# A change to a kernel

A Trainium2 kernel in Tile. Each change is traced through the code before it is run; then its result is given, and at the end why.

## The kernel

This version passes the check below. Parts that the changes do not touch are left out, as marked.

~~~python
from contextlib import ExitStack
import numpy as np
import concourse.bass as bass
import concourse.tile as tile
from concourse import mybir
from concourse._compat import with_exitstack
F32 = mybir.dt.float32
I32 = mybir.dt.int32
AF = mybir.ActivationFunctionType
ALU = mybir.AluOpType
AX = mybir.AxisListType
PSUM = bass.MemoryType.PSUM
DRAM = bass.MemoryType.DRAM
EngineType = mybir.EngineType
ORDERED = {EngineType.PE, EngineType.DVE, EngineType.Activation, EngineType.Pool, EngineType.SP}
P = 128
W = 256
HEADS = 4
DH = 32
NREL = 23
SCALE = DH ** -0.5
NEG = -1.0e30
NPAIR = 16
XC = 131
XW = 272
DEN_LOW, DEN_HIGH = 1.0e-24, 1.0e36
def host_constants():
# ... lines 28 to 41 left out
    hot = np.zeros((HEADS, 32, 64), np.float32)
# ... lines 43 to 53 left out
    for e in range(2):
        keep[:, 6 * e : 6 * e + 6, e, 0] = 1.0
        keep[:, 12:18, e, 0] = 1.0
        keep[:, 18 + e, e, 1] = 1.0
    sel = np.zeros((4, 32, P), np.float32)
    for ch in range(P):
        sel[:, ch % 8, ch] = 1.0
    return {
        "c_ident": ident,
        "c_sel": sel.reshape(P, P),
        "c_gavg": gavg,
        "c_kb": kb.reshape(P, 60),
        "c_flag": flag.reshape(2, 4 * NPAIR, 32),
        "c_hot": hot.reshape(P, 64),
        "c_keep": keep.reshape(P, 4),
    }
class Norms:
    def __init__(self, nc, glob, small, gavg, ns):
        self.nc, self.glob, self.small, self.gavg, self.ns = nc, glob, small, gavg, ns
    def new(self, name, tag):
        return self.glob.tile([P, self.ns * 4, 6], F32, tag=tag, name=name)
    def chunk(self, st, n, t):
        for c in range(t.shape[1] // 2):
            self.nc.vector.bn_stats(
                st[:, n + c, :], t[:, 2 * c : 2 * c + 2, :].rearrange("p a w -> p (a w)")
            )
    def group(self, st, ps_pool, name):
        nc, glob, small, gavg = self.nc, self.glob, self.small, self.gavg
        mv = small.tile([P, 2], F32, tag="mv", name=f"mv_{name}")
        nc.vector.bn_aggr(mv, st.rearrange("p n k -> p (n k)"))
        pm = ps_pool.tile([P, 512], F32, tag="pj", name=f"pm_{name}")
        nc.tensor.matmul(pm[:, 0:1], gavg, mv[:, 0:1], start=True, stop=True)
        mean = glob.tile([P, 1], F32, tag=f"mean_{name}", name=f"mean_{name}")
        nc.vector.tensor_copy(mean, pm[:, 0:1])
        d = small.tile([P, 1], F32, tag="d", name=f"d_{name}")
        nc.vector.tensor_sub(d, mv[:, 0:1], mean)
        q = small.tile([P, 1], F32, tag="q", name=f"q_{name}")
        nc.vector.tensor_mul(q, d, d)
        nc.vector.tensor_add(q, q, mv[:, 1:2])
        pv = ps_pool.tile([P, 512], F32, tag="pj", name=f"pv_{name}")
        nc.tensor.matmul(pv[:, 0:1], gavg, q, start=True, stop=True)
        v = small.tile([P, 1], F32, tag="v", name=f"v_{name}")
        nc.vector.tensor_scalar(v, pv[:, 0:1], 1e-5, None, ALU.add)
        sd = small.tile([P, 1], F32, tag="sd", name=f"sd_{name}")
        nc.scalar.activation(sd, v, AF.Sqrt)
        r0 = small.tile([P, 1], F32, tag="r0", name=f"r0_{name}")
# ... lines 100 to 103 left out
        rstd = glob.tile([P, 1], F32, tag=f"rstd_{name}", name=f"rstd_{name}")
        nc.vector.reciprocal(rstd, r0)
        return mean, rstd
def attention_fast(tc, io, x1_d, norm, st_x, st_y, tags, ends):
    nc = tc.nc
    x = io["x"]
    NB, _, H, _ = x.shape
    NS = H // 8
    NU = 2 * NB * NS
    with ExitStack() as l0:
        cst = l0.enter_context(tc.tile_pool(name="f_cst", bufs=1))
        ps_pj = l0.enter_context(tc.tile_pool(name="f_pj", bufs=4, space=PSUM))
        ps_s = l0.enter_context(tc.tile_pool(name="f_s", bufs=1, space=PSUM))
        def cload(name, src, shape):
            t = cst.tile(shape, F32, tag=f"f_{name}", name=f"f_{name}")
            nc.sync.dma_start(t, src)
            return t
        wqkvT = cload("wqkvT", io["w_qkvT"], [P, 3 * P])
        woT = cload("woT", io["w_outT"], [P, P])
        hot = cload("hot", io["c_hot"], [P, 64])
        keep = cload("keep", io["c_keep"], [P, 4])
        wq_s = cst.tile([P, P], F32, tag="f_wq_s", name="f_wq_s")
        nc.scalar.mul(wq_s, wqkvT[:, 0:P], SCALE)
        wkT = wqkvT[:, P : 2 * P]
        wvT = wqkvT[:, 2 * P : 3 * P]
        xn = [cst.tile([P, 2, 2, XC, 6], F32, tag=f"f_xn{i}", name=f"f_xn{i}") for i in range(2)]
        kt = [
            [cst.tile([P, 2, XC, 6], F32, tag=f"f_kt{r}{i}", name=f"f_kt{r}{i}") for i in range(2)]
            for r in range(2)
        ]
        vt = cst.tile([P, NPAIR, HEADS, 2, 33], F32, tag="f_vt", name="f_vt")
        sc = [ps_s.tile([P, 512], F32, tag=f"s{h}", name=f"f_s{h}") for h in range(HEADS)]
        xq = cst.tile([P, 4, 4, 4, 2 * NPAIR], F32, tag="f_xq", name="f_xq")
        wb = cst.tile([P, 4, 4, HEADS, 32], F32, tag="f_wb", name="f_wb")
        for i in range(2):
            nc.gpsimd.memset(xn[i], 0.0)
            for r in range(2):
                nc.gpsimd.memset(kt[r][i], 0.0)
        nc.gpsimd.memset(vt, 0.0)
        for c in range(2):
            nc.gpsimd.memset(vt[64 * c : 64 * c + 64, :, :, c, 32:33], 1.0)
        nc.gpsimd.memset(wb, 0.0)
        with ExitStack() as setup:
            sp = setup.enter_context(tc.tile_pool(name="f_setup", bufs=6))
            wq_nat = sp.tile([P, P], F32, tag="wq_nat", name="f_wq_nat", bufs=1)
            nc.sync.dma_start(wq_nat, io["w_q"])
            relT = sp.tile([P, 2 * NREL], F32, tag="relT", name="f_relT", bufs=1)
            nc.sync.dma_start(relT, io["relT"])
            g_rel = sp.tile([P, HEADS, 2 * NREL], F32, tag="g_rel", name="f_g_rel", bufs=1)
            for h in range(HEADS):
                pg = ps_pj.tile([P, 512], F32, tag="pj", name=f"f_pg_{h}")
# ... lines 155 to 168 left out
            for s in range(NS):
                t = sp.tile([P, 8, W], F32, tag="sx", name=f"f_sx_0_{s}")
                nc.sync.dma_start(t, x[0, :, 8 * s : 8 * s + 8, :])
                norm.chunk(st_x[0], 4 * s, t)
        rawp = l0.enter_context(tc.tile_pool(name="f_raw", bufs=4))
        x1p = l0.enter_context(tc.tile_pool(name="f_x1", bufs=2))
        wk = l0.enter_context(tc.tile_pool(name="f_wk", bufs=2))
        raws, norms, qs, cfs, pts, ots, rcs, ons, x1s = ({} for _ in range(9))
        def stats_chunk(b, c):
            t = rawp.tile([P, 4, W], F32, tag="sx", name=f"f_sx_{b}_{c}", bufs=2)
            nc.sync.dma_start(t, x[b, :, 4 * c : 4 * c + 4, :])
            norm.chunk(st_x[b], 2 * c, t)
        def load_rows(k):
            b, s = divmod(k, NS)
            t = rawp.tile([P, 10, W], F32, tag="raw", name=f"f_raw_{k}")
            n = min(10, H - 8 * s)
            nc.sync.dma_start(t[:, 0:n, :], x[b, :, 8 * s : 8 * s + n, :])
            raws[k] = t
        def normalise(k):
            b, s = divmod(k, NS)
            if s == 0:
                norms[b] = norm.group(st_x[b], ps_pj, f"x{b}")
                st_y[b] = norm.new(f"st_y{b}", tags[(2 * b + 2) % 3])
                if b + 1 < NB:
                    st_x[b + 1] = norm.new(f"st_x{b + 1}", tags[(2 * b + 1) % 3])
            mean, rstd = norms[b]
            cur, prev = xn[k % 2], xn[(k + 1) % 2]
            cells = cur.rearrange("p r c j i -> p (r c) j i")
            if s == 0:
                nc.gpsimd.memset(cells[:, :, :, 0:1], 0.0)
                lo = 0
            else:
                nc.gpsimd.tensor_copy(
                    cells[:, :, :, 0:2], prev.rearrange("p r c j i -> p (r c) j i")[:, :, :, 4:6]
                )
                lo = 1
            hi = min(10, H - 8 * s) // 2
            rows = raws[k].rearrange("p (i r) (j c) -> p c r j i", r=2, c=2)
            for c in range(2):
                nc.vector.tensor_scalar(
                    cur[:, :, c, 1:129, 1 + lo : 1 + hi], rows[:, c, :, :, lo:hi], mean, rstd,
                    ALU.subtract, ALU.mult,
                )
            if hi < 5:
                nc.gpsimd.memset(cells[:, :, :, 1 + hi : 6], 0.0)
        def by_place(k, columns):
            cells = xn[k % 2].rearrange("p r c j i -> p (r c) j i")[:, :, 1:129, 1:5]
            for t2 in columns:
                nc.gpsimd.tensor_copy(xq[:, t2], cells.rearrange("p a (m b) i -> p b i a m", b=4)[:, t2])
        def old_keys(u):
            k, r = divmod(u, 2)
            if k % NS > 0:
                nc.gpsimd.tensor_copy(kt[r][k % 2][:, :, :, 0:2], kt[r][(k + 1) % 2][:, :, :, 4:6])
        def keys(u):
            k, r = divmod(u, 2)
            s = k % NS
            cur, xt = kt[r][k % 2], xn[k % 2]
            def part(c, lo, hi):
                n = hi - lo
                pk = ps_pj.tile([P, 512], F32, tag="pj", name=f"f_pk_{u}_{c}_{lo}")
                nc.tensor.matmul(
                    pk[:, : n * P], wkT, xt[:, r, c, 1:129, lo:hi], start=True, stop=True
                )
                nc.scalar.copy(
                    cur[:, c, 1:129, lo:hi], pk[:, : n * P].rearrange("p (j i) -> p j i", i=n)
                )
            parts = [(c, 0, 2) for c in range(2)] if s == 0 else []
            return [lambda p=p: part(*p) for p in parts + [(c, 2, 6) for c in range(2)]]
        def queries(u):
            k, r = divmod(u, 2)
            q = wk.tile([P, 2, 512], F32, tag="q", name=f"f_q_{u}")
            qs[u] = q
            def part(c):
                pq = ps_pj.tile([P, 512], F32, tag="pj", name=f"f_pq_{u}_{c}")
                nc.tensor.matmul(
                    pq, wq_s, xn[k % 2][:, r, c, 1:129, 1:5], start=True, stop=True
                )
                nc.scalar.copy(q[:, c, :], pq)
            return [lambda c=c: part(c) for c in range(2)]
        def coefficients(k, t2):
            if t2 == 0:
                cfs[k] = wk.tile([P, 4, NPAIR, 2, 4, 4], F32, tag="cf", name=f"f_cf_{k}")
            cf = cfs[k].rearrange("p a n e b t -> p e b t (a n)")
            bank = []
            def part(t1):
                if t1 == 0:
                    bank.append(ps_pj.tile([P, 512], F32, tag="pj", name=f"f_pa_{k}_{t2}"))
                pa = bank[0]
                nc.tensor.matmul(
                    pa[:, P * t1 : P * t1 + P], wb[:, t2, t1].rearrange("p h x -> p (h x)"),
                    xq[:, t2, t1].rearrange("p a m -> p (a m)"), start=True, stop=True,
                )
                if t1 == 3:
                    by_e = pa.rearrange("p (t m e) -> p e t m", t=4, e=2)
                    nc.scalar.activation(
                        cf[:, 0, t2], by_e[:, 0], AF.Identity, bias=keep[:, 1:2], scale=keep[:, 0:1]
                    )
                    nc.vector.tensor_scalar(
                        cf[:, 1, t2], by_e[:, 1], keep[:, 2:3], keep[:, 3:4], ALU.mult, ALU.add
                    )
            return [lambda t=t: part(t) for t in range(4)]
        def values(u, j):
            k, r = divmod(u, 2)
            xt = xn[k % 2].rearrange("p r c j i -> p r c (j i)")
            bank = []
            def part(n):
                if n == 0:
                    bank.append(ps_pj.tile([P, 512], F32, tag="pj", name=f"f_pv_{u}_{j}"))
                pv = bank[0]
                for c in range(2):
                    o = 48 * (4 * j + n)
                    nc.tensor.matmul(
                        pv[64 * c : 64 * c + 64, P * n : P * n + P], xt[:, r, c, o : o + 64], wvT,
                        start=True, stop=True,
                    )
                if n == 3:
                    for c in range(2):
                        rows = slice(64 * c, 64 * c + 64)
                        (nc.vector.tensor_copy if c else nc.scalar.copy)(
                            vt[rows, 4 * j : 4 * j + 4, :, c, 0:32],
                            pv[rows].rearrange("p (n h d) -> p n h d", n=4, h=HEADS),
                        )
            return [lambda n=n: part(n) for n in range(4)]
        def biases(u):
            k, r = divmod(u, 2)
            for h in range(HEADS):
                rows = slice(32 * h, 32 * h + 32)
                for c in range(2):
                    nc.tensor.matmul(
                        sc[h][64 * c : 64 * c + 64, :], hot[rows, :],
                        cfs[k].rearrange("p a n e b t -> p a (n e b t)")[rows, 2 * r + c],
                        start=True, stop=False, skip_group_check=True,
                    )
        def scores(u, half):
            k, r = divmod(u, 2)
            keys_k = kt[r][k % 2].rearrange("p c j i -> p c (j i)")
            for n in range(8 * half, 8 * half + 8):
                for h in range(HEADS):
                    rows = slice(32 * h, 32 * h + 32)
                    for c in range(2):
                        nc.tensor.matmul(
                            sc[h][64 * c : 64 * c + 64, 32 * n : 32 * n + 32],
                            keys_k[rows, c, 48 * n : 48 * n + 64], qs[u][rows, c, 32 * n : 32 * n + 32],
                            start=False, stop=n == NPAIR - 1, skip_group_check=True,
                        )
            if half:
                pts[u] = wk.tile([P, HEADS, 512], F32, tag="p", name=f"f_p_{u}", bufs=1)
                for h in range(HEADS):
                    nc.scalar.activation(pts[u][:, h], sc[h], AF.Exp)
        def attend(u):
            p = pts.pop(u)
            ons[0] = on = wk.tile([P, 2, NPAIR, 32], F32, tag="on", name=f"f_on_{u}", bufs=1)
            k, r = divmod(u, 2)
            if r == 0:
                rcs[0] = wk.tile([P, 2, NPAIR, 2, 1], F32, tag="rc", name=f"f_rc_{k}")
            for lo, hi in ((0, 6), (6, 11), (11, NPAIR)):
                bank = ps_pj.tile([P, 512], F32, tag="pj", name=f"f_o_{u}_{lo}")
                po = bank[:, 0 : 66 * (hi - lo)].rearrange("p (n c d) -> p n c d", c=2, d=33)
                for n in range(lo, hi):
                    for h in range(HEADS):
                        nc.tensor.matmul(
                            po[32 * h : 32 * h + 32, n - lo], p[:, h, 32 * n : 32 * n + 32],
                            vt[:, n, h], start=True, stop=True,
                        )
                rc = rcs[0][:, r, lo:hi]
                nc.vector.reciprocal(rc, po[:, :, :, 32:33])
                nc.vector.tensor_tensor(
                    on[:, :, lo:hi].rearrange("p c n d -> p n c d"), po[:, :, :, 0:32],
                    rc.to_broadcast([P, hi - lo, 2, 32]), ALU.mult,
                )
        def turn(u):
            k, r = divmod(u, 2)
            on = ons[0]
            for c in range(2):
                ot = wk.tile([P, 512], F32, tag=f"ot{c}", name=f"f_ot_{u}_{c}", bufs=1)
                nc.vector.transpose(ot, on[:, c].rearrange("p n d -> p (n d)"))
                ots[u, c] = ot
            if r == 1:
                flat = rcs[0].rearrange("p a b c d -> p (a b c d)")
                ok = wk.tile([P, 4 * NPAIR], F32, tag="ok", name=f"f_ok_{k}")
                nc.vector.tensor_scalar(ok, flat, 1.0 / DEN_HIGH, None, ALU.is_ge)
                nc.vector.scalar_tensor_tensor(ok, flat, 1.0 / DEN_LOW, ok, ALU.is_le, ALU.mult)
                nc.vector.tensor_reduce(ends[:, k : k + 1], ok, AX.X, ALU.min)
        def project(u):
            k, r = divmod(u, 2)
            b, s = divmod(k, NS)
            x1s[u] = x1 = x1p.tile([P, 4, W], F32, tag="x1", name=f"f_x1_{u}")
            for c in range(2):
                py = ps_pj.tile([P, 512], F32, tag="pj", name=f"f_py_{u}_{c}")
                nc.tensor.matmul(py, woT, ots.pop((u, c)), start=True, stop=True)
                nc.vector.tensor_tensor(
                    x1[:, :, c:W:2], py.rearrange("p (m t) -> p t m", t=4), raws[k][:, r:8:2, c:W:2],
                    ALU.add,
                )
            nc.sync.dma_start(x1_d[b][s][:, r:8:2, :], x1)
            if r == 1:
                del raws[k]
        def result_stats(u):
            k, r = divmod(u, 2)
            norm.chunk(st_y[k // NS], 4 * (k % NS) + 2 * r, x1s.pop(u))
        def emit(parts):
            for f in parts:
                f()
        load_rows(0)
        load_rows(1)
        with tc.manual_schedule(engines=ORDERED):
            normalise(0)
            by_place(0, range(4))
            emit(keys(0) + queries(0))
            for t2 in range(4):
                emit(coefficients(0, t2))
            for u in range(NU + 1):
                k, r = divmod(u, 2)
                b, s = divmod(k, NS)
                if u == NU:
                    project(u - 1)
                    result_stats(u - 1)
                    break
                later, more = u + 1 < NU, k + 1 < NB * NS
                if r == 0:
                    if k + 2 < NB * NS:
                        load_rows(k + 2)
                    if more:
                        normalise(k + 1)
                if more:
                    by_place(k + 1, (2 * r, 2 * r + 1))
                if later:
                    old_keys(u + 1)
                biases(u)
                scores(u, 0)
                for j in range(4):
                    emit(values(u, j))
                scores(u, 1)
                if b + 1 < NB and s + 1 < NS:
                    stats_chunk(b + 1, 2 * s + r)
                    if u < 2:
                        stats_chunk(b + 1, 2 * NS - 2 + u)
                if later:
                    emit(keys(u + 1))
                if u > 0:
                    project(u - 1)
                attend(u)
                if more:
                    emit(coefficients(k + 1, 2 * r) + coefficients(k + 1, 2 * r + 1))
                turn(u)
                if u > 0:
                    result_stats(u - 1)
                if later:
                    emit(queries(u + 1))
                del qs[u]
def convolutions_fast(tc, io, x1_d, norm, st_y, out):
    nc = tc.nc
    NB, _, H, _ = io["x"].shape
    NS = H // 8
    with ExitStack() as l1:
        cst = l1.enter_context(tc.tile_pool(name="f_l1c", bufs=1))
        rawp = l1.enter_context(tc.tile_pool(name="f_raw1", bufs=4))
        tp = l1.enter_context(tc.tile_pool(name="f_t1", bufs=2))
        wk = l1.enter_context(tc.tile_pool(name="f_wk1", bufs=2))
        ps_pj = l1.enter_context(tc.tile_pool(name="f_ps_pj1", bufs=1, space=PSUM))
        ps_a = l1.enter_context(tc.tile_pool(name="f_ps_a", bufs=2, space=PSUM))
        ps_g = l1.enter_context(tc.tile_pool(name="f_ps_g", bufs=1, space=PSUM))
        ps_b = l1.enter_context(tc.tile_pool(name="f_ps_b", bufs=1, space=PSUM))
        w1 = cst.tile([P, 5, P], F32, tag="w1", name="w1")
        nc.sync.dma_start(w1, io["w1T"])
        w3 = cst.tile([P, 3], F32, tag="w3", name="w3")
        nc.sync.dma_start(w3, io["w3"])
        w4 = cst.tile([P, 3, 32], F32, tag="w4", name="w4")
        nc.sync.dma_start(w4, io["w4g"])
        sel = cst.tile([P, P], F32, tag="sel", name="sel")
        nc.sync.dma_start(sel, io["c_sel"])
        w1s = cst.tile([P, 2, P], F32, tag="w1s", name="w1s")
        nc.vector.tensor_add(w1s[:, 0], w1[:, 4], w1[:, 3])
        nc.vector.tensor_add(w1s[:, 1], w1[:, 2], w1[:, 1])
        xn = [cst.tile([P, 12, 260], F32, tag=f"xm{i}", name=f"xm{i}") for i in range(2)]
# ... lines 444 to 446 left out
        def load_rows1(b, s):
            if s == 0:
                pre = rawp.tile([P, 8, W], F32, tag="raw", name=f"raw1_{b}_pre")
                nc.sync.dma_start(pre[:, 5:8, :], x1_d[b][0][:, 0:3, :])
                raws[b, -1] = pre
            t = rawp.tile([P, 8, W], F32, tag="raw", name=f"raw1_{b}_{s}")
            nc.sync.dma_start(t[:, 0:5, :], x1_d[b][s][:, 3:8, :])
            if s + 1 < NS:
                nc.sync.dma_start(t[:, 5:8, :], x1_d[b][s + 1][:, 0:3, :])
            raws[b, s] = t
# ... lines 457 to 473 left out
        def start_strip(k):
            b, s = divmod(k, NS)
            if s == 0:
                norms[b] = norm.group(st_y[b], ps_pj, f"y{b}")
            load_rows1(b, s)
            normalise1(b, s, k, *norms[b])
        start_strip(0)
        for k in range(NB * NS):
            b, s = divmod(k, NS)
            xt = xn[k % 2]
            t1 = tp.tile([P, 10, W], F32, tag="t1", name=f"t1_{k}")
            if s == 0:
                nc.gpsimd.memset(t1[:, 0:1, :], 0.0)
                pa = ps_a.tile([P, 512], F32, tag="a", name=f"a_{k}_first")
# ... lines 488 to 498 left out
            sm = tp.tile([P, 6, W], F32, tag="sm", name=f"sm_{k}")
# ... lines 500 to 507 left out
            p0 = wk.tile([P, 4, W], F32, tag="p0", name=f"p0_{k}")
            p1 = tp.tile([P, 5, W], F32, tag="p1", name=f"p1_{k}")
            def taps(name, out, n, terms):
                pa = ps_a.tile([P, 512], F32, tag="a", name=f"a_{k}_{name}")
                for i, (w, rows) in enumerate(terms):
                    nc.tensor.matmul(
                        pa[:, : n * W], w, rows, start=i == 0, stop=i == len(terms) - 1
                    )
                if out is not None:
                    nc.scalar.copy(out.rearrange("p r w -> p (r w)"), pa[:, : n * W])
                return pa
            def rows(j, n=2):
                return xt[:, j : j + 2 * n - 1 : 2, 2 : 2 + W]
            if s == 0:
# ... lines 522 to 548 left out
            pg = ps_g.tile([P, 512], F32, tag="g", name=f"g_{k}")
# ... lines 550 to 556 left out
            t4 = wk.tile([P, 512], F32, tag="t4", name=f"t4_{k}")
            nc.scalar.copy(t4, pg)
            t3 = wk.tile([P, 8, W], F32, tag="t3", name=f"t3_{k}")
# ... lines 560 to 564 left out
            y = wk.tile([P, 8, W], F32, tag="y", name=f"y_{k}")
            for j in range(4):
                pb = ps_b.tile([P, 512], F32, tag=f"b{j}", name=f"b_{k}_{j}")
# ... lines 568 to 580 left out
def kernel_body(tc, io, out):
    nc = tc.nc
    NB, _, H, _ = io["x"].shape
    NS = H // 8
    with ExitStack() as ctx:
        glob = ctx.enter_context(tc.tile_pool(name="f_glob", bufs=1))
        dram = ctx.enter_context(tc.tile_pool(name="f_dram", bufs=1, space=DRAM))
        small = ctx.enter_context(tc.tile_pool(name="f_small", bufs=4))
        gavg = glob.tile([P, P], F32, tag="f_gavg", name="f_gavg")
        nc.sync.dma_start(gavg, io["c_gavg"])
        x1_d = [
            [dram.tile([P, 8, W], F32, tag=f"f_x1_{b}_{s}", name=f"f_x1_{b}_{s}") for s in range(NS)]
# ... lines 593 to 597 left out
        ends = glob.tile([P, NB * NS], F32, tag="f_ends", name="f_ends")
# ... lines 599 to 604 left out
def in_range(tc, glob, ends):
    nc = tc.nc
    with ExitStack() as ctx:
        sp = ctx.enter_context(tc.tile_pool(name="f_range", bufs=1))
        ps = ctx.enter_context(tc.tile_pool(name="f_range_ps", bufs=1, space=PSUM))
        both = sp.tile([P, 1], F32, tag="both", name="both")
        nc.vector.tensor_reduce(both, ends, AX.X, ALU.min)
        ones = sp.tile([P, 1], F32, tag="ones", name="ones")
        nc.vector.memset(ones, 1.0)
        total = ps.tile([P, 512], F32, tag="total", name="total")
        nc.tensor.matmul(total[0:1, 0:1], both, ones, start=True, stop=True)
        good = glob.tile([1, 1], I32, tag="good", name="good")
# ... lines 617 to 619 left out
def tile_halo_attention_then_conv(ctx: ExitStack, tc: tile.TileContext, io, out):
    nc = tc.nc
    x = io["x"]
    NB, _, H, _ = x.shape
    NS = H // 8
    glob = ctx.enter_context(tc.tile_pool(name="glob", bufs=1))
    dram = ctx.enter_context(tc.tile_pool(name="dram", bufs=1, space=DRAM))
    small = ctx.enter_context(tc.tile_pool(name="small", bufs=4))
    def load(name, src, shape):
        t = glob.tile(shape, F32, tag=name, name=name)
        nc.sync.dma_start(t, src)
        return t
    ident = load("ident", io["c_ident"], [P, P])
    gavg = load("gavg", io["c_gavg"], [P, P])
    x1_d = [
        [dram.tile([P, 8, W], F32, tag=f"x1_{b}_{s}", name=f"x1_{b}_{s}") for s in range(NS)]
        for b in range(NB)
    ]
    def new_stats(name, tag):
        return glob.tile([P, NS * 4, 6], F32, tag=tag, name=name)
    def chunk_stats(st, n, t):
        for c in range(t.shape[1] // 2):
            nc.vector.bn_stats(st[:, n + c, :], t[:, 2 * c : 2 * c + 2, :].rearrange("p a w -> p (a w)"))
    def group_norm(st, ps_pool, name):
        mv = small.tile([P, 2], F32, tag="mv", name=f"mv_{name}")
        nc.vector.bn_aggr(mv, st.rearrange("p n k -> p (n k)"))
        pm = ps_pool.tile([P, 512], F32, tag="pj", name=f"pm_{name}")
        nc.tensor.matmul(pm[:, 0:1], gavg, mv[:, 0:1], start=True, stop=True)
        mean = glob.tile([P, 1], F32, tag=f"mean_{name}", name=f"mean_{name}")
        nc.vector.tensor_copy(mean, pm[:, 0:1])
        d = small.tile([P, 1], F32, tag="d", name=f"d_{name}")
        nc.vector.tensor_sub(d, mv[:, 0:1], mean)
        q = small.tile([P, 1], F32, tag="q", name=f"q_{name}")
        nc.vector.tensor_mul(q, d, d)
        nc.vector.tensor_add(q, q, mv[:, 1:2])
        pv = ps_pool.tile([P, 512], F32, tag="pj", name=f"pv_{name}")
        nc.tensor.matmul(pv[:, 0:1], gavg, q, start=True, stop=True)
        v = small.tile([P, 1], F32, tag="v", name=f"v_{name}")
        nc.vector.tensor_scalar(v, pv[:, 0:1], 1e-5, None, ALU.add)
        sd = small.tile([P, 1], F32, tag="sd", name=f"sd_{name}")
        nc.scalar.activation(sd, v, AF.Sqrt)
        r0 = small.tile([P, 1], F32, tag="r0", name=f"r0_{name}")
# ... lines 662 to 665 left out
        rstd = glob.tile([P, 1], F32, tag=f"rstd_{name}", name=f"rstd_{name}")
# ... lines 667 to 669 left out
    with ExitStack() as l0:
        cst = l0.enter_context(tc.tile_pool(name="l0c", bufs=1))
        ps_pj = l0.enter_context(tc.tile_pool(name="ps_pj", bufs=3, space=PSUM))
        ps_s = l0.enter_context(tc.tile_pool(name="ps_s", bufs=2, space=PSUM))
        ps_t = l0.enter_context(tc.tile_pool(name="ps_t", bufs=1, space=PSUM))
        ps_o = l0.enter_context(tc.tile_pool(name="ps_o", bufs=1, space=PSUM))
        def cload(name, src, shape):
            t = cst.tile(shape, F32, tag=name, name=name)
            nc.sync.dma_start(t, src)
            return t
# ... lines 680 to 682 left out
        wq_s = cst.tile([P, P], F32, tag="wq_s", name="wq_s")
# ... lines 684 to 686 left out
        wb = cst.tile([P, 4, 8, HEADS, 32], F32, tag="wb", name="wb")
        xn = [cst.tile([P, 12, XW], F32, tag=f"xn{i}", name=f"xn{i}") for i in range(2)]
        kt = [cst.tile([P, 4, 6, 130], F32, tag=f"kt{i}", name=f"kt{i}") for i in range(2)]
        qbd = [cst.tile([P, NPAIR, HEADS, 4, 8], F32, tag=f"qbd{i}", name=f"qbd{i}") for i in range(2)]
        abd = cst.tile([P, 4, NPAIR, HEADS, 4, 8], F32, tag="abd", name="abd")
        xu = [cst.tile([P, NPAIR, 6, 10], F32, tag=f"xu{i}", name=f"xu{i}") for i in range(2)]
        pt = [cst.tile([P, 8, 64], F32, tag=f"pt{i}", name=f"pt{i}") for i in range(3)]
        vt = [cst.tile([P, 4, HEADS, 33], F32, tag=f"vt{i}", name=f"vt{i}") for i in range(3)]
# ... lines 695 to 707 left out
        sp = setup.enter_context(tc.tile_pool(name="setup", bufs=1))
        wq_nat = sp.tile([P, P], F32, tag="wq_nat", name="wq_nat")
        nc.sync.dma_start(wq_nat, io["w_q"])
        relT = sp.tile([P, 2 * NREL], F32, tag="relT", name="relT")
        nc.sync.dma_start(relT, io["relT"])
        g_rel = sp.tile([P, HEADS, 2 * NREL], F32, tag="g_rel", name="g_rel")
        for h in range(HEADS):
            pg = ps_pj.tile([P, 512], F32, tag="pj", name=f"pg_{h}")
# ... lines 716 to 730 left out
        for s in range(NS):
            t = sp.tile([P, 8, W], F32, tag="sx", name=f"sx_0_{s}", bufs=6)
# ... lines 733 to 735 left out
        rawp = l0.enter_context(tc.tile_pool(name="raw", bufs=3))
        x1p = l0.enter_context(tc.tile_pool(name="x1", bufs=3))
        wk = l0.enter_context(tc.tile_pool(name="wk", bufs=2))
        def stats_chunk(b, c):
            t = rawp.tile([P, 4, W], F32, tag="sx", name=f"sx_{b}_{c}", bufs=2)
            nc.sync.dma_start(t, x[b, :, 4 * c : 4 * c + 4, :])
            chunk_stats(st_x[b], 2 * c, t)
        raws = {}
        def load_rows(b, s):
            if s == 0:
                pre = rawp.tile([P, 2, W], F32, tag="pre", name=f"raw_{b}_pre", bufs=1)
                nc.sync.dma_start(pre, x[b, :, 0:2, :])
                raws[b, -1] = pre
            t = rawp.tile([P, 8, W], F32, tag="raw", name=f"raw_{b}_{s}")
            n = min(8, H - 8 * s - 2)
            nc.sync.dma_start(t[:, 0:n, :], x[b, :, 8 * s + 2 : 8 * s + 2 + n, :])
            raws[b, s] = t
        def normalise(b, s, k, mean, rstd):
            cur, prev = xn[k % 2], xn[(k + 1) % 2]
            if s == 0:
                nc.gpsimd.memset(cur[:, 0:2, :], 0.0)
                nc.vector.tensor_scalar(
                    cur[:, 2:4, 2 : 2 + W], raws[b, -1], mean, rstd, ALU.subtract, ALU.mult
                )
            else:
                nc.gpsimd.tensor_copy(cur[:, 0:4, 0:260], prev[:, 8:12, 0:260])
            n = min(8, H - 8 * s - 2)
            nc.vector.tensor_scalar(
                cur[:, 4 : 4 + n, 2 : 2 + W], raws[b, s][:, 0:n, :], mean, rstd, ALU.subtract, ALU.mult
            )
            if n < 8:
                nc.gpsimd.memset(cur[:, 4 + n : 12, :], 0.0)
        def keys(b, s, k):
            cur, prev = kt[k % 2], kt[(k + 1) % 2]
            xt = xn[k % 2]
            if s > 0:
                nc.gpsimd.tensor_copy(cur[:, :, 0:2, :], prev[:, :, 4:6, :])
            for ab in range(4):
                r, c = ab // 2, ab % 2
                for lo, hi in ((0, 2), (2, 6)) if s == 0 else ((2, 6),):
                    n = hi - lo
                    pk = ps_pj.tile([P, 512], F32, tag="pj", name=f"pk_{k}_{ab}_{lo}")
                    nc.tensor.matmul(
                        pk[:, : n * P], wkT, xt[:, 2 * lo + r : 2 * hi : 2, 2 + c : 2 + W : 2],
                        start=True, stop=True,
                    )
                    nc.scalar.copy(
                        cur[:, ab, lo:hi, 1:129], pk[:, : n * P].rearrange("p (r c) -> p r c", c=P)
                    )
        def unfold(k, ab):
            r, c = ab // 2, ab % 2
            xv = xn[k % 2].rearrange("p r (k c) -> p k r c", c=16)
            nc.gpsimd.tensor_copy(xu[ab % 2][:, :, :, 0:8], xv[:, 0:NPAIR, r : r + 11 : 2, c : c + 15 : 2])
            nc.gpsimd.tensor_copy(xu[ab % 2][:, :, :, 8:10], xv[:, 1 : NPAIR + 1, r : r + 11 : 2, c : c + 3 : 2])
        def biases(k):
            xv = xn[k % 2].rearrange("p r (k c) -> p r c k", c=16)
            for t1 in range(4):
                pa = ps_pj.tile([P, 512], F32, tag="pj", name=f"pa_{k}_{t1}")
                for v in range(8):
                    col = 2 + 8 * (v // 4) + 2 * (v % 4)
                    c, k0 = col % 16, col // 16
                    nc.tensor.matmul(
                        pa[:, 64 * v : 64 * v + 64],
                        wb[:, t1, v].rearrange("p h r -> p (h r)"),
                        xv[:, 2 + 2 * t1 : 4 + 2 * t1, c : c + 2, k0 : k0 + NPAIR],
                        start=True, stop=True,
                    )
                for h in range(HEADS):
                    nc.scalar.copy(
                        abd[32 * h : 32 * h + 16, :, :, h, t1, :].rearrange("p k n v -> p (k n) v"),
                        pa[32 * h : 32 * h + 16, :].rearrange("p (v m) -> p m v", v=8),
                    )
        def queries(k, ab):
            r, c = ab // 2, ab % 2
            pq = ps_pj.tile([P, 512], F32, tag="pj", name=f"pq_{k}_{ab}")
            nc.tensor.matmul(
                pq, wq_s, xn[k % 2][:, 2 + r : 10 : 2, 2 + c : 2 + W : 2], start=True, stop=True
            )
            for h in range(HEADS):
                nc.scalar.copy(
                    qbd[ab % 2][32 * h : 32 * h + 32, :, h].rearrange("p n t v -> p t n v"),
                    pq[32 * h : 32 * h + 32, :].rearrange("p (t n v) -> p t n v", t=4, v=8),
                )
        def values(i):
            k, g = divmod(i, 8)
            ab, half = divmod(g, 2)
            pv = ps_pj.tile([P, 512], F32, tag="pj", name=f"pv_{i}")
            for j in range(8):
                r0 = 64 * (j % 2)
                nc.tensor.matmul(
                    pv[r0 : r0 + 60, P * (j // 2) : P * (j // 2) + P],
                    xu[ab % 2][:, 8 * half + j].rearrange("p r c -> p (r c)"), wvT, start=True, stop=True,
                )
            for r0 in (0, 64):
                (nc.vector.tensor_copy if r0 else nc.scalar.copy)(
                    vt[i % 3][r0 : r0 + 60, :, :, 0:32],
                    pv[r0 : r0 + 60, :].rearrange("p (j h d) -> p j h d", j=4, h=HEADS),
                )
        def scores(i):
            k, g = divmod(i, 8)
            ab, half = divmod(g, 2)
            ps = ps_s.tile([P, 8, 64], F32, tag="s", name=f"s_{i}")
            for j in range(8):
                c0 = 8 * (8 * half + j)
                dst = ps[:, j, 0:60]
                nc.tensor.matmul(
                    dst, qbd[ab % 2][:, 8 * half + j].rearrange("p h t v -> p (h t v)"),
                    kt[k % 2][:, ab, :, c0 : c0 + 10], start=True, stop=False,
                )
                nc.tensor.matmul(
                    dst, abd[:, ab, 8 * half + j].rearrange("p h t v -> p (h t v)"), kb,
                    start=False, stop=True,
                )
            mx = wk.tile([P, 8, 1], F32, tag="mx", name=f"mx_{i}")
            nc.vector.tensor_reduce(mx, ps[:, :, 0:60], AX.X, ALU.max)
            p = pt[i % 3]
            nc.vector.tensor_tensor(p[:, :, 0:60], ps[:, :, 0:60], mx.to_broadcast([P, 8, 60]), ALU.subtract)
            nc.scalar.activation(p[:, :, 0:60], p[:, :, 0:60], AF.Exp)
        pts = {}
        def transposes(i):
            p = pt[i % 3]
            pp = ps_t.tile([P, 4, P], F32, tag="t", name=f"t_{i}")
            for j in range(4):
                nc.tensor.transpose(pp[:, j, :], p[:, 2 * j : 2 * j + 2, :].rearrange("p a b -> p (a b)"), ident)
            t = wk.tile([P, 4, P], F32, tag="ptT", name=f"ptT_{i}")
            if i % 2:
                nc.scalar.copy(t, pp)
            else:
                nc.vector.tensor_copy(t, pp)
            pts[i] = t
        po = {}
        def attend(i):
            half = i % 2
            if half == 0:
                for par in range(2):
                    po[par] = ps_o.tile([P, 8, 33], F32, tag=f"o{par}", name=f"o_{i}_{par}")
            t = pts.pop(i)
            v = vt[i % 3]
            for j in range(4):
                for par in range(2):
                    r0 = 64 * par
                    for h in range(HEADS):
                        nc.tensor.matmul(
                            po[par][32 * h : 32 * h + 32, 4 * half + j, :],
                            t[r0 : r0 + 60, j, 32 * h : 32 * h + 32],
                            v[r0 : r0 + 60, j, h, :],
                            start=True, stop=True,
                        )
        ots = {}
        def head_outputs(i):
            on = wk.tile([P, 8, 2, 32], F32, tag="on", name=f"on_{i}", bufs=1)
            for par in range(2):
                rc = wk.tile([P, 8, 1], F32, tag="rc", name=f"rc_{i}_{par}")
                nc.vector.reciprocal(rc, po[par][:, :, 32:33])
                nc.vector.tensor_tensor(
                    on[:, :, par, :], po[par][:, :, 0:32], rc.to_broadcast([P, 8, 32]), ALU.mult
                )
            ot = wk.tile([P, 512], F32, tag="ot", name=f"ot_{i}")
            nc.vector.transpose(ot, on.rearrange("p a b d -> p (a b d)"))
            ots[i] = ot
        x1s = {}
        def project(i, b, s):
            k, g = divmod(i, 8)
            ab = g // 2
            r, c = ab // 2, ab % 2
            if c == 0:
                x1s[0] = x1p.tile([P, 4, W], F32, tag="x1", name=f"x1_{k}_{r}")
            x1 = x1s[0]
            ot = ots.pop(i)
            py = ps_pj.tile([P, 512], F32, tag="pj", name=f"py_{i}")
            nc.tensor.matmul(
                py, woT, ot.rearrange("p (n t q) -> p t n q", n=NPAIR, t=4), start=True, stop=True
            )
            pr = py.rearrange("p (t c) -> p t c", t=4)
            above = raws[b, s - 1] if s == 0 else raws[b, s - 1][:, 6:8, :]
            nc.vector.tensor_tensor(x1[:, 0, c:W:2], pr[:, 0, :], above[:, r, c:W:2], ALU.add)
            nc.vector.tensor_tensor(
                x1[:, 1:4, c:W:2], pr[:, 1:4, :], raws[b, s][:, r:6:2, c:W:2], ALU.add
            )
            if c == 1:
                nc.gpsimd.dma_start(x1_d[b][s][:, r:8:2, :], x1)
                chunk_stats(st_y[b], 4 * s + 2 * r, x1)
            if ab == 3:
                del raws[b, s - 1]
        norms = {}
        def prepare(k):
            b, s = divmod(k, NS)
            if s == 0:
                norms[b] = group_norm(st_x[b], ps_pj, f"x{b}")
                st_y[b] = new_stats(f"st_y{b}", f"st{(2 * b + 2) % 3}")
                if b + 1 < NB:
                    st_x[b + 1] = new_stats(f"st_x{b + 1}", f"st{(2 * b + 1) % 3}")
            normalise(b, s, k, *norms[b])
            keys(b, s, k)
# ... lines 930 to 960 left out
    with ExitStack() as l1:
        cst = l1.enter_context(tc.tile_pool(name="l1c", bufs=1))
        rawp = l1.enter_context(tc.tile_pool(name="raw1", bufs=4))
        tp = l1.enter_context(tc.tile_pool(name="t1", bufs=2))
        wk = l1.enter_context(tc.tile_pool(name="wk1", bufs=2))
        ps_pj = l1.enter_context(tc.tile_pool(name="ps_pj1", bufs=1, space=PSUM))
        ps_a = l1.enter_context(tc.tile_pool(name="ps_a", bufs=3, space=PSUM))
        ps_b = l1.enter_context(tc.tile_pool(name="ps_b", bufs=3, space=PSUM))
        w1 = cst.tile([P, 5, P], F32, tag="w1", name="w1")
        nc.sync.dma_start(w1, io["w1T"])
        w3 = cst.tile([P, 3], F32, tag="w3", name="w3")
        nc.sync.dma_start(w3, io["w3"])
        w4 = cst.tile([P, 3, P], F32, tag="w4", name="w4")
        nc.sync.dma_start(w4, io["w4"])
        xn = [cst.tile([P, 12, 260], F32, tag=f"xm{i}", name=f"xm{i}") for i in range(2)]
# ... lines 976 to 978 left out
        def load_rows1(b, s):
            if s == 0:
                pre = rawp.tile([P, 8, W], F32, tag="raw", name=f"raw1_{b}_pre")
                nc.sync.dma_start(pre[:, 5:8, :], x1_d[b][0][:, 0:3, :])
                raws[b, -1] = pre
            t = rawp.tile([P, 8, W], F32, tag="raw", name=f"raw1_{b}_{s}")
            nc.sync.dma_start(t[:, 0:5, :], x1_d[b][s][:, 3:8, :])
            if s + 1 < NS:
                nc.sync.dma_start(t[:, 5:8, :], x1_d[b][s + 1][:, 0:3, :])
            raws[b, s] = t
# ... lines 989 to 1005 left out
        def start_strip(k):
            b, s = divmod(k, NS)
            if s == 0:
                norms[b] = group_norm(st_y[b], ps_pj, f"y{b}")
            load_rows1(b, s)
            normalise1(b, s, k, *norms[b])
        start_strip(0)
        for k in range(NB * NS):
            b, s = divmod(k, NS)
            xt = xn[k % 2]
            t1 = tp.tile([P, 10, W], F32, tag="t1", name=f"t1_{k}")
            if s == 0:
                nc.gpsimd.memset(t1[:, 0:1, :], 0.0)
                pa = ps_a.tile([P, 512], F32, tag="a", name=f"a_{k}_first")
# ... lines 1020 to 1030 left out
            for j in (2, 4, 6, 8):
                n = 1 if j == 8 and s + 1 == NS else 2
                pa = ps_a.tile([P, 512], F32, tag="a", name=f"a_{k}_{j}")
# ... lines 1034 to 1039 left out
            t3 = wk.tile([P, 8, W], F32, tag="t3", name=f"t3_{k}")
# ... lines 1041 to 1045 left out
            y = wk.tile([P, 8, W], F32, tag="y", name=f"y_{k}")
            for j in range(0, 8, 2):
                pb = ps_b.tile([P, 512], F32, tag="b", name=f"b_{k}_{j}")
# ... lines 1049 to 1063 left out
def lay_out(inputs):
# ... lines 1065 to 1070 left out
    return {
# ... lines 1072 to 1075 left out
        "relT": c(np.tile(rel, (HEADS, 1))),
        "w1T": c(np.asarray(inputs["L1_conv_w1"])[:, :, :, 0].transpose(1, 2, 0)),
        "w3": c(np.asarray(inputs["L1_conv_w3"])[:, 0, :, 0]),
        "w4": c(np.tile(w4, (1, 1, P // w4.shape[-1]))),
# ... lines 1080 to 1082 left out
def kernel(**inputs):
# ... lines 1084 to 1087 left out
    io = {
        n: nc.dram_tensor(f"in_{n}", a.shape, mybir.dt.from_np(a.dtype), kind="ExternalInput").ap()
        for n, a in arrays.items()
    }
    out = nc.dram_tensor("out", arrays["x"].shape, F32, kind="ExternalOutput").ap()
# ... lines 1093 to 1097 left out
~~~

## The check

Each version is built for the chip and then run in the instruction-level simulator with its race detector on. The run must end, and the outputs must be finite and agree with the reference within bounds. A version can fail by a data race, a semaphore race, a deadlock, NaN or inf, wrong values, a read of memory that it has not written, or a refusal by the build. The simulator fills memory that was never written with NaN and refuses most reads of bytes that still belong to an earlier tile. Tile gives a tile its slot at its first write; tiles of one tag take their slots in the order in which the code first writes them, while other ready work may be reordered; a deadlock over slots is found when the kernel is built. The race detector takes semaphore waits and drains, with what follows from them, as order. Queue order serves between TensorE's matmuls and transposes, except in the row-tile case below; on another engine it does not order a compute instruction's write after an earlier compute instruction's read, whatever the distance. It also counts as data races, when nothing orders them, two engines on one PSUM bank and 32-partition quadrant, reads included; two matmuls from different row tiles of one tiling mode into one bank and quadrant; and two Pool instructions in which different Q7 cores both read or both write the same 16 partitions, the cores being counted from each operand's start partition. A wait on an engine's compute instruction covers its earlier compute instructions. Most reads of SBUF or PSUM bytes last written under another tensor's name are refused, padding included.

## Change 1, to the kernel above

~~~diff
--- before.py
+++ after.py
@@ -66,6 +66,7 @@
         "c_flag": flag.reshape(2, 4 * NPAIR, 32),
         "c_hot": hot.reshape(P, 64),
         "c_keep": keep.reshape(P, 4),
+        "c_head": np.stack([(np.arange(P) // DH % 2 == i) for i in range(2)], 1).astype(np.float32),
     }
 class Norms:
     def __init__(self, nc, glob, small, gavg, ns):
@@ -122,6 +123,7 @@
         woT = cload("woT", io["w_outT"], [P, P])
         hot = cload("hot", io["c_hot"], [P, 64])
         keep = cload("keep", io["c_keep"], [P, 4])
+        head = cload("head", io["c_head"], [P, 2])
         wq_s = cst.tile([P, P], F32, tag="f_wq_s", name="f_wq_s")
         nc.scalar.mul(wq_s, wqkvT[:, 0:P], SCALE)
         wkT = wqkvT[:, P : 2 * P]
@@ -132,7 +134,10 @@
             for r in range(2)
         ]
         vt = cst.tile([P, NPAIR, HEADS, 2, 33], F32, tag="f_vt", name="f_vt")
-        sc = [ps_s.tile([P, 512], F32, tag=f"s{h}", name=f"f_s{h}") for h in range(HEADS)]
+        sc = [
+            [ps_s.tile([P, 8, 2, 32], F32, tag=f"s{g}{i}", name=f"f_s{g}{i}") for i in range(2)]
+            for g in range(2)
+        ]
         xq = cst.tile([P, 4, 4, 4, 2 * NPAIR], F32, tag="f_xq", name="f_xq")
         wb = cst.tile([P, 4, 4, HEADS, 32], F32, tag="f_wb", name="f_wb")
         for i in range(2):
@@ -236,14 +241,18 @@
             return [lambda p=p: part(*p) for p in parts + [(c, 2, 6) for c in range(2)]]
         def queries(u):
             k, r = divmod(u, 2)
-            q = wk.tile([P, 2, 512], F32, tag="q", name=f"f_q_{u}")
+            q = wk.tile([P, 2, NPAIR, 2, 32], F32, tag="q", name=f"f_q_{u}")
             qs[u] = q
             def part(c):
                 pq = ps_pj.tile([P, 512], F32, tag="pj", name=f"f_pq_{u}_{c}")
                 nc.tensor.matmul(
                     pq, wq_s, xn[k % 2][:, r, c, 1:129, 1:5], start=True, stop=True
                 )
-                nc.scalar.copy(q[:, c, :], pq)
+                for i in range(2):
+                    nc.scalar.activation(
+                        q[:, c, :, i], pq.rearrange("p (n x) -> p n x", n=NPAIR), AF.Copy,
+                        scale=head[:, i : i + 1],
+                    )
             return [lambda c=c: part(c) for c in range(2)]
         def coefficients(k, t2):
             if t2 == 0:
@@ -270,51 +279,54 @@
         def values(u, j):
             k, r = divmod(u, 2)
             xt = xn[k % 2].rearrange("p r c j i -> p r c (j i)")
-            bank = []
-            def part(n):
-                if n == 0:
-                    bank.append(ps_pj.tile([P, 512], F32, tag="pj", name=f"f_pv_{u}_{j}"))
-                pv = bank[0]
+            pv = ps_pj.tile([P, 512], F32, tag="pj", name=f"f_pv_{u}_{j}")
+            for n in range(4):
+                o = 48 * (4 * j + n)
                 for c in range(2):
-                    o = 48 * (4 * j + n)
                     nc.tensor.matmul(
                         pv[64 * c : 64 * c + 64, P * n : P * n + P], xt[:, r, c, o : o + 64], wvT,
                         start=True, stop=True,
                     )
-                if n == 3:
-                    for c in range(2):
-                        rows = slice(64 * c, 64 * c + 64)
-                        (nc.vector.tensor_copy if c else nc.scalar.copy)(
-                            vt[rows, 4 * j : 4 * j + 4, :, c, 0:32],
-                            pv[rows].rearrange("p (n h d) -> p n h d", n=4, h=HEADS),
-                        )
-            return [lambda n=n: part(n) for n in range(4)]
-        def biases(u):
+            for c in range(2):
+                rows = slice(64 * c, 64 * c + 64)
+                (nc.vector.tensor_copy if c else nc.scalar.copy)(
+                    vt[rows, 4 * j : 4 * j + 4, :, c, 0:32],
+                    pv[rows].rearrange("p (n h d) -> p n h d", n=4, h=HEADS),
+                )
+        def biases(u, turn):
             k, r = divmod(u, 2)
-            for h in range(HEADS):
-                rows = slice(32 * h, 32 * h + 32)
-                for c in range(2):
-                    nc.tensor.matmul(
-                        sc[h][64 * c : 64 * c + 64, :], hot[rows, :],
-                        cfs[k].rearrange("p a n e b t -> p a (n e b t)")[rows, 2 * r + c],
-                        start=True, stop=False, skip_group_check=True,
-                    )
-        def scores(u, half):
-            k, r = divmod(u, 2)
-            keys_k = kt[r][k % 2].rearrange("p c j i -> p c (j i)")
-            for n in range(8 * half, 8 * half + 8):
-                for h in range(HEADS):
+            for i in range(2):
+                half = (i + turn) % 2
+                for h in (i, i + 2):
                     rows = slice(32 * h, 32 * h + 32)
                     for c in range(2):
                         nc.tensor.matmul(
-                            sc[h][64 * c : 64 * c + 64, 32 * n : 32 * n + 32],
-                            keys_k[rows, c, 48 * n : 48 * n + 64], qs[u][rows, c, 32 * n : 32 * n + 32],
-                            start=False, stop=n == NPAIR - 1, skip_group_check=True,
+                            sc[h // 2][half][64 * c : 64 * c + 64, :, i], hot[rows, :],
+                            cfs[k][rows, 2 * r + c, 8 * half : 8 * half + 8].rearrange(
+                                "p n e b t -> p n (e b t)"
+                            ),
+                            start=True, stop=False, skip_group_check=True,
                         )
-            if half:
-                pts[u] = wk.tile([P, HEADS, 512], F32, tag="p", name=f"f_p_{u}", bufs=1)
-                for h in range(HEADS):
-                    nc.scalar.activation(pts[u][:, h], sc[h], AF.Exp)
+        def scores(u):
+            k, r = divmod(u, 2)
+            keys_k = kt[r][k % 2].rearrange("p c j i -> p c (j i)")
+            for n in range(NPAIR):
+                for g in range(2):
+                    rows = slice(64 * g, 64 * g + 64)
+                    for c in range(2):
+                        nc.tensor.matmul(
+                            sc[g][n // 8][64 * c : 64 * c + 64, n % 8].rearrange("p i x -> p (i x)"),
+                            keys_k[rows, c, 48 * n : 48 * n + 64],
+                            qs[u][rows, c, n].rearrange("p i x -> p (i x)"),
+                            start=False, stop=n % 8 == 7, skip_group_check=True,
+                        )
+            pts[u] = wk.tile([P, 2, NPAIR, 2, 32], F32, tag="p", name=f"f_p_{u}", bufs=1)
+            for half in range(2):
+                for g in range(2):
+                    nc.scalar.activation(
+                        pts[u][:, g, 8 * half : 8 * half + 8].rearrange("p n i x -> p (n i x)"),
+                        sc[g][half].rearrange("p n i x -> p (n i x)"), AF.Exp,
+                    )
         def attend(u):
             p = pts.pop(u)
             ons[0] = on = wk.tile([P, 2, NPAIR, 32], F32, tag="on", name=f"f_on_{u}", bufs=1)
@@ -327,7 +339,7 @@
                 for n in range(lo, hi):
                     for h in range(HEADS):
                         nc.tensor.matmul(
-                            po[32 * h : 32 * h + 32, n - lo], p[:, h, 32 * n : 32 * n + 32],
+                            po[32 * h : 32 * h + 32, n - lo], p[:, h // 2, n, h % 2],
                             vt[:, n, h], start=True, stop=True,
                         )
                 rc = rcs[0][:, r, lo:hi]
@@ -374,48 +386,42 @@
         with tc.manual_schedule(engines=ORDERED):
             normalise(0)
             by_place(0, range(4))
-            emit(keys(0) + queries(0))
             for t2 in range(4):
                 emit(coefficients(0, t2))
-            for u in range(NU + 1):
+            biases(0, 0)
+            emit(queries(0) + keys(0))
+            for u in range(NU):
                 k, r = divmod(u, 2)
                 b, s = divmod(k, NS)
-                if u == NU:
-                    project(u - 1)
-                    result_stats(u - 1)
-                    break
                 later, more = u + 1 < NU, k + 1 < NB * NS
                 if r == 0:
                     if k + 2 < NB * NS:
                         load_rows(k + 2)
                     if more:
                         normalise(k + 1)
+                elif b + 1 < NB:
+                    stats_chunk(b + 1, 2 * s)
+                    stats_chunk(b + 1, 2 * s + 1)
                 if more:
                     by_place(k + 1, (2 * r, 2 * r + 1))
                 if later:
                     old_keys(u + 1)
-                biases(u)
-                scores(u, 0)
+                biases(u, 1)
+                scores(u)
                 for j in range(4):
-                    emit(values(u, j))
-                scores(u, 1)
-                if b + 1 < NB and s + 1 < NS:
-                    stats_chunk(b + 1, 2 * s + r)
-                    if u < 2:
-                        stats_chunk(b + 1, 2 * NS - 2 + u)
-                if later:
-                    emit(keys(u + 1))
-                if u > 0:
-                    project(u - 1)
-                attend(u)
+                    values(u, j)
                 if more:
                     emit(coefficients(k + 1, 2 * r) + coefficients(k + 1, 2 * r + 1))
+                attend(u)
                 turn(u)
+                if later:
+                    biases(u + 1, 0)
+                    emit(queries(u + 1) + keys(u + 1))
                 if u > 0:
                     result_stats(u - 1)
-                if later:
-                    emit(queries(u + 1))
+                project(u)
                 del qs[u]
+            result_stats(NU - 1)
 def convolutions_fast(tc, io, x1_d, norm, st_y, out):
     nc = tc.nc
     NB, _, H, _ = io["x"].shape
~~~

### Trace

1. Hunks in order.
 - `host_constants`: new array `c_head`, [128, 2].
 - `cload("head", ...)`: one small SBUF tile.
 - `sc`: four flat banks indexed by head become `sc[g][i]`, [P, 8, 2, 32], which is 512 fp32 and one bank each.
 - `queries`: `q` grows from [P, 2, 512] to [P, 2, 16, 2, 32], with two scaled copies per bank.
 - `values`: the same matmuls, emitted directly.
 - `biases(u, turn)`: half of the heads per bank and turn.
 - `scores(u)`: K=64 matmuls for two heads at once; `pts` becomes [P, 2, 16, 2, 32].
 - `attend`: indexes `p[:, h // 2, n, h % 2]`.
 - Main loop: `stats_chunk` moves to r == 1 with chunks 2s and 2s+1; `biases` is split in two; `project(u)` moves into its own trip; `queries`, `keys` and `coefficients` are reordered.

2. Is `head` written before use? `cload` issues `nc.sync.dma_start(t, src)` into it, and `scale=head[:, i : i + 1]` reads it later under the same name. The array is 128 x 2, and `np.arange(P) // DH % 2 == i` selects heads of parity i. A [128,1] scale operand on an ACTIVATE that reads PSUM and writes SBUF is an ordinary form. How `c_head` reaches `io` lies in `kernel`, partly left out; the printed loop `for n, a in arrays.items()` takes names generally.

3. PSUM and SBUF space. `f_pj` has 4 slots of one bank and `f_s` four tags of one bank: 8 banks, unchanged. `q` is 2*16*2*32*4 = 8192 bytes against 4096, with two slots: 8 KiB more. `p` stays at 8192 bytes. H is not printed, so the total cannot be formed exactly. The large printed tiles (about 85 KiB constants, 49 KiB `wk`, 56 KiB raw and x1) stay near 190 KiB before `glob`, against about 208 KiB usable.

4. Layout of queries, scores and attend. `pq` has columns (j, i), 128*4 = 512, and `(n x)` with x = 32 puts pair n in 32n..32n+31, as before. `q[:, c, n, i]` holds that block with the other parity's heads zeroed. For g = 0, n = 0, rows 0..63 contract keys of heads 0 and 1; the 64 columns are (i, x), so column block i holds only head i. For g = 1 the heads are 2 and 3. Output `sc[g][n // 8][..., n % 8]` is 64 columns; for n = 15 it is bank half 1, index 7. Exp copies each bank into `pts[u][:, g, 8 * half : ...]`, and attend reads `p[:, h // 2, n, h % 2]`. These agree.

5. Bias coverage. Turn 0: i = 0 gives half 0, heads 0 and 2; i = 1 gives half 1, heads 1 and 3. Turn 1: i = 0 gives half 1, heads 0 and 2; i = 1 gives half 0, heads 1 and 3. Every (g, half, i) is written once per u. The moving operand is 8 by 32 = 256 columns, and the output is [64, 8, 32] with step 64. Shapes agree.

6. Can two row tiles meet in one bank? `sc[0][0]` takes head 0 (row 0) in turn 0 and head 1 (row 32) in turn 1. Between them stand `emit(queries(u + 1) + keys(u + 1))`, whose `pj` banks ScalarE reads; before turn 1 TensorE reuses such a bank and waits for that read, which follows turn 0's matmuls. Within one turn no bank gets two heads. The scores of g use rows 64g into their own banks, and the two g never share one.

7. What do the written bits do in `sc[0][0]`? Turn 0 writes columns i = 0 with `start=True`, on partitions 0..63 and 64..127. Turn 1 writes columns i = 1 of the same bank and same quadrants, again with `start=True, stop=False`. The Trainium skill's PSUM page states that a first matmul clears the bits of the whole 2 KiB bank on the quadrants it writes, not only its own columns. After turn 1 the i = 0 columns keep their data but have clear bits. `scores` runs with `start=False` over both i, so it overwrites the i = 0 columns and adds on the i = 1 columns. Head 0's bias is lost in half 0, and head 1's in half 1 (there turn 1 writes i = 0). Heads 2 and 3 lose theirs alike. The old code had one starting matmul per bank and quadrant set. The consequence is finite wrong scores.

8. Statistics of the next image. The old loop had `if b + 1 < NB and s + 1 < NS`, and for u < 2 also chunk `2 * NS - 2 + u`, so all 2*NS chunks were issued before the last strip. The new one is `elif b + 1 < NB:` with chunks 2s and 2s+1 at r == 1. Trips with b = 0: u = 1 gives s = 0, chunks 0 and 1; a middle trip u = 2s+1 gives 2s and 2s+1; the last, u = 2*NS-1, gives 2*NS-2 and 2*NS-1.

9. When are they consumed? At u = 2*NS-2, r = 0 and k = NS-1, `if more: normalise(k + 1)` runs with k + 1 = NS, hence b = 1, s = 0, and calls `norm.group(st_x[b], ps_pj, f"x{b}")`. Its `nc.vector.bn_aggr(mv, st.rearrange("p n k -> p (n k)"))` reads all 4*NS entries. At that trip only chunks 0..2*NS-3 have been written, entries 0..4*NS-5. Entries 4*NS-4..4*NS-1 are written one trip later, at u = 2*NS-1. Could the scheduler move that write earlier? `normalise` stands first in program order, and a dependency for a later write holds the write after the read; `manual_schedule` over `ORDERED` also keeps engine order.

10. What is in those entries? `st_x[1]` comes from `norm.new(f"st_x{b + 1}", tags[(2 * b + 1) % 3])`, a fresh tile; only `norm.chunk` fills it, two entries per four-row `stats_chunk`. No printed memset covers it. `bn_aggr` therefore reads never-written bytes whenever NB > 1. NB is not printed, but the rotation over three tags and the `b + 1 < NB` branches are written for more than one image.

11. Remaining moves. `biases(u+1, 0)` at r = 1 needs `cfs[k+1]` for t2 = 0..3; `coefficients(k + 1, 2)` and `(k + 1, 3)` precede it in that trip. `project(u)` reads `ots[u, c]`, written by `turn(u)` just before. `x1` has two slots; `result_stats(u - 1)` precedes `project(u)`. `del raws[k]` at r == 1 follows the residual reads. `values` overwrites `vt` after the previous `attend`, as before.

12. Weighing. Two faults stand. The lost bias (step 7) gives finite wrong values, found only at the comparison. The early aggregation (steps 8 to 10) is certain on every schedule when NB > 1, and reads four unwritten statistics entries during the run, before any output is compared; its NaN would also spread through the mean. The forecast is failure by a read of memory never written, with wrong values as the fallback if there is only one image.

Verdict before the run: it reads memory that it has not written, or goes out of bounds (chance of passing: 3 in 100).

### Result

The version read memory that it had not written, or went out of bounds.

~~~text
RuntimeError: Attempt to read data for sbuf tensor st_x1_464 (id: 70) accessed memory that's partially uninitialized
~~~

## Trying a fix

Steps 8 to 10 found it: `st_x1_464` is the tile `st_x1`, partially filled when `bn_aggr` reads it. The last strip's two chunks must precede `normalise(k + 1)`; strip 0 can take them. Step 7's bias loss, a separate fault, needs turn 1 without a clearing start.

~~~diff
--- before.py
+++ after.py
@@ -306,5 +306,5 @@
                                 "p n e b t -> p n (e b t)"
                             ),
-                            start=True, stop=False, skip_group_check=True,
+                            start=turn == 0, stop=False, skip_group_check=True,
                         )
         def scores(u):
@@ -400,7 +400,10 @@
                     if more:
                         normalise(k + 1)
-                elif b + 1 < NB:
+                elif b + 1 < NB and s + 1 < NS:
                     stats_chunk(b + 1, 2 * s)
                     stats_chunk(b + 1, 2 * s + 1)
+                    if s == 0:
+                        stats_chunk(b + 1, 2 * NS - 2)
+                        stats_chunk(b + 1, 2 * NS - 1)
                 if more:
                     by_place(k + 1, (2 * r, 2 * r + 1))
~~~

All 2*NS chunks are now issued once each before the last strip, so the aggregation finds 4*NS entries. Turn 0 clears each bank's bits on both column tiles; turn 1 then overwrites its clear columns and keeps turn 0's bits, so scores add to both. Four chunks share two `sx` slots in order, without a cycle, and no space is added. The remaining risk is a race or another value fault later in the run. Chance of passing: 85 in 100.

The patched version passed the check.

The pass confirms that the statistics are complete when they are aggregated; the patched version was not run on a chip. The patch cures that fault. Both hunks went into one run, so the need for `start=turn == 0` is argued, not proven. Trip u = 1 now carries four chunks, and the last strip none. Spreading the last pair over the first two trips, as before the change, would serve as well.

## Why change 1 failed

The deciding rule is the check's: most reads of memory never written are refused, `bn_aggr`'s among them. `norm.new` returns a fresh tile and no printed line fills it but `norm.chunk`.

Before the change, `if u < 2:` with `stats_chunk(b + 1, 2 * NS - 2 + u)` brought the last strip's chunks forward. A chip would be harmed as well: by the code, mean and variance would include stale SBUF bytes and lack the statistics of eight rows; not run.

The trace in hindsight. The forecast was right. Steps 8 to 10 decided it: the chunk indices per trip, the reader one trip before the last two chunks, and the lack of any other printed writer. The result settles the doubt left there, since a tile named `st_x1` shows that a second image exists.

Step 7's second fault could not show in the failing run, which stopped before any output was compared. The patched version mends it together with the first, so its pass agrees with the bank-wide clearing of step 7 without testing it alone. Step 2 rested on the left-out part of `kernel`, and step 3 on an unprinted H.

To carry over. When writes that fill a tile part by part are moved within a loop, list which parts exist at the trip where the whole tile is read. Here that reader is the prefetching `normalise(k + 1)`, which runs at the start of an image's last strip.
